# Moving the third chunk of the shared expert's output into the routed-tile loop, with its PSUM bank, its waits and the tile schedule

A Trainium2 kernel in raw Bass, reviewed for correctness before it was run.

## The reference

~~~python
import numpy as np
import jax
import jax.numpy as jnp
def _softmax(x, axis=-1):
    return jax.nn.softmax(x, axis=axis)
def _gelu(x):
    return jax.nn.gelu(x, approximate=True)
def _silu(x):
    return jax.nn.silu(x)
def _sigmoid(x):
    return jax.nn.sigmoid(x)
def _layernorm(x, axis=-1, eps=1e-05):
    m = jnp.mean(x, axis=axis, keepdims=True)
    v = jnp.var(x, axis=axis, keepdims=True)
    return (x - m) / jnp.sqrt(v + eps)
def _scatter_add(tgt, idx, src, axis=0):
    return tgt.at[idx].add(src)
def _segment_sum(src, seg, n):
    return jax.ops.segment_sum(src, seg, n)
kernel_name = 'mk_decoder_postln_d1_seqx_r8_6158b8'
def setup_inputs(seed: int=0):
    np.random.seed(seed)
    _w = jnp.asarray
    def _rec_inputs():
        import jax
        import jax.numpy as jnp
        _rk = jax.random.key(seed)
        x = -0.0002928 + 1 * jax.random.normal(jax.random.fold_in(_rk, 1), (32, 64, 128), jnp.float32)
        _lenS = 64 - jax.random.randint(jax.random.fold_in(_rk, 7), (32,), 0, max(1, 64 // 4) + 1, jnp.int32)
        _lenS2 = 64 - jax.random.randint(jax.random.fold_in(_rk, 8), (32,), 0, max(1, 64 // 4) + 1, jnp.int32)
        _ctx_1024P = jax.random.normal(jax.random.fold_in(_rk, 11), (32, 16, 128), jnp.float32)
        _ctx_1024c = jax.random.dirichlet(jax.random.fold_in(_rk, 511), 0.3 * jnp.ones((16,), jnp.float32), (32, 64))
        _ctx_1024t = jnp.einsum('bsk,bkd->bsd', _ctx_1024c, _ctx_1024P)
        _ctx_1024t = _ctx_1024t * jax.lax.rsqrt(jnp.mean(jnp.square(_ctx_1024t)) + 1e-12) * 0.953939
        ctx_1024 = -1.39393e-06 + 0.999914 * (_ctx_1024t + 0.3 * jax.random.normal(jax.random.fold_in(_rk, 611), (32, 64, 128), jnp.float32))
        return (x, ctx_1024)
    x, ctx_1024 = _rec_inputs()
    def _L0_attn_setup():
        import jax, jax.numpy as jnp
        import numpy as np
        NUM_HEADS = 16
        CHUNK_SIZE = 64
        NEG_INF = -1000000000.0
        def chunk_mask(seq_len, chunk_size):
            idx = jnp.arange(seq_len)
            cid = idx // chunk_size
            future = idx[None, :] > idx[:, None]
            diff_chunk = cid[None, :] != cid[:, None]
            return future & diff_chunk
        key = jax.random.key(seed)
        k1, k2, k3 = jax.random.split(key, 3)
        S, B, E = (256, 2, 128)
        x = jax.random.normal(k1, (S, B, E), dtype=jnp.float32)
        in_proj_w = jax.random.normal(k2, (3 * E, E), dtype=jnp.float32) * E ** (-0.5)
        in_proj_b = jnp.zeros((3 * E,), dtype=jnp.float32)
        out_proj_w = jax.random.normal(k3, (E, E), dtype=jnp.float32) * E ** (-0.5)
        out_proj_b = jnp.zeros((E,), dtype=jnp.float32)
        return {'x': x, 'in_proj_w': in_proj_w, 'in_proj_b': in_proj_b, 'out_proj_w': out_proj_w, 'out_proj_b': out_proj_b}
    _L0_attn_all = _L0_attn_setup()
    _L0_attn_in = {k: v for k, v in _L0_attn_all.items() if k in ('in_proj_w', 'in_proj_b', 'out_proj_w', 'out_proj_b')}
    del _L0_attn_all
    def _L0_xattn_setup():
        import jax, jax.numpy as jnp
        import numpy as np
        N, T, HID, H = (2, 256, 128, 16)
        D = HID // H
        key = jax.random.key(seed)
        ks = jax.random.split(key, 11)
        s = 1.0 / np.sqrt(HID)
        return {'q': jax.random.normal(ks[0], (N, T, HID), jnp.float32), 'k': jax.random.normal(ks[1], (N, T, HID), jnp.float32), 'v': jax.random.normal(ks[2], (N, T, HID), jnp.float32), 'Wq': jax.random.normal(ks[3], (HID, HID), jnp.float32) * s, 'bq': jnp.zeros((HID,), jnp.float32), 'Wk': jax.random.normal(ks[4], (HID, HID), jnp.float32) * s, 'bk': jnp.zeros((HID,), jnp.float32), 'Wv': jax.random.normal(ks[5], (HID, HID), jnp.float32) * s, 'bv': jnp.zeros((HID,), jnp.float32), 'Wo': jax.random.normal(ks[6], (HID, HID), jnp.float32) * s, 'bo': jnp.zeros((HID,), jnp.float32)}
    _L0_xattn_all = _L0_xattn_setup()
    _L0_xattn_in = {k: v for k, v in _L0_xattn_all.items() if k in ('Wq', 'bq', 'Wk', 'bk', 'Wv', 'bv', 'Wo', 'bo')}
    del _L0_xattn_all
    def _L0_ffn_setup():
        import jax, jax.numpy as jnp
        import numpy as np
        D_MODEL = 128
        D_FF = 512
        NUM_M = 2
        E_ROUTER = 8 * NUM_M - 1
        D_FF_R = D_FF // NUM_M
        TOP_K = NUM_M * 2 - 1
        B, T = (2, 256)
        def _expert_stack(x, W1, b1, W2, b2):
            h = jax.nn.gelu(jnp.einsum('btd,edf->ebtf', x, W1) + b1[:, None, None, :], approximate=False)
            return jnp.einsum('ebtf,efd->ebtd', h, W2) + b2[:, None, None, :]
        key = jax.random.key(seed)
        ks = jax.random.split(key, 12)
        s = lambda fan_in: 1.0 / np.sqrt(fan_in)
        x = jax.random.normal(ks[0], (B, T, D_MODEL), dtype=jnp.float32)
        sW1 = jax.random.uniform(ks[1], (1, D_MODEL, D_FF), jnp.float32, -s(D_MODEL), s(D_MODEL))
        sb1 = jax.random.uniform(ks[2], (1, D_FF), jnp.float32, -s(D_MODEL), s(D_MODEL))
        sW2 = jax.random.uniform(ks[3], (1, D_FF, D_MODEL), jnp.float32, -s(D_FF), s(D_FF))
        sb2 = jax.random.uniform(ks[4], (1, D_MODEL), jnp.float32, -s(D_FF), s(D_FF))
        rW1 = jax.random.uniform(ks[5], (E_ROUTER, D_MODEL, D_FF_R), jnp.float32, -s(D_MODEL), s(D_MODEL))
        rb1 = jax.random.uniform(ks[6], (E_ROUTER, D_FF_R), jnp.float32, -s(D_MODEL), s(D_MODEL))
        rW2 = jax.random.uniform(ks[7], (E_ROUTER, D_FF_R, D_MODEL), jnp.float32, -s(D_FF_R), s(D_FF_R))
        rb2 = jax.random.uniform(ks[8], (E_ROUTER, D_MODEL), jnp.float32, -s(D_FF_R), s(D_FF_R))
        gW = jax.random.uniform(ks[9], (D_MODEL, E_ROUTER), jnp.float32, -s(D_MODEL), s(D_MODEL))
        gb = jax.random.uniform(ks[10], (E_ROUTER,), jnp.float32, -s(D_MODEL), s(D_MODEL))
        return {'x': x, 'sW1': sW1, 'sb1': sb1, 'sW2': sW2, 'sb2': sb2, 'rW1': rW1, 'rb1': rb1, 'rW2': rW2, 'rb2': rb2, 'gW': gW, 'gb': gb}
    _L0_ffn_all = _L0_ffn_setup()
    _L0_ffn_in = {k: v for k, v in _L0_ffn_all.items() if k in ('sW1', 'sb1', 'sW2', 'sb2', 'rW1', 'rb1', 'rW2', 'rb2', 'gW', 'gb')}
    del _L0_ffn_all
    return {'x': x, 'ctx_1024': ctx_1024, 'L0_attn_in_proj_w': _L0_attn_in['in_proj_w'], 'L0_attn_in_proj_b': _L0_attn_in['in_proj_b'], 'L0_attn_out_proj_w': _L0_attn_in['out_proj_w'], 'L0_attn_out_proj_b': _L0_attn_in['out_proj_b'], 'L0_xattn_Wq': _L0_xattn_in['Wq'], 'L0_xattn_bq': _L0_xattn_in['bq'], 'L0_xattn_Wk': _L0_xattn_in['Wk'], 'L0_xattn_bk': _L0_xattn_in['bk'], 'L0_xattn_Wv': _L0_xattn_in['Wv'], 'L0_xattn_bv': _L0_xattn_in['bv'], 'L0_xattn_Wo': _L0_xattn_in['Wo'], 'L0_xattn_bo': _L0_xattn_in['bo'], 'L0_ffn_sW1': _L0_ffn_in['sW1'], 'L0_ffn_sb1': _L0_ffn_in['sb1'], 'L0_ffn_sW2': _L0_ffn_in['sW2'], 'L0_ffn_sb2': _L0_ffn_in['sb2'], 'L0_ffn_rW1': _L0_ffn_in['rW1'], 'L0_ffn_rb1': _L0_ffn_in['rb1'], 'L0_ffn_rW2': _L0_ffn_in['rW2'], 'L0_ffn_rb2': _L0_ffn_in['rb2'], 'L0_ffn_gW': _L0_ffn_in['gW'], 'L0_ffn_gb': _L0_ffn_in['gb']}
def reference(x, ctx_1024, L0_attn_in_proj_w, L0_attn_in_proj_b, L0_attn_out_proj_w, L0_attn_out_proj_b, L0_xattn_Wq, L0_xattn_bq, L0_xattn_Wk, L0_xattn_bk, L0_xattn_Wv, L0_xattn_bv, L0_xattn_Wo, L0_xattn_bo, L0_ffn_sW1, L0_ffn_sb1, L0_ffn_sW2, L0_ffn_sb2, L0_ffn_rW1, L0_ffn_rb1, L0_ffn_rW2, L0_ffn_rb2, L0_ffn_gW, L0_ffn_gb):
    import jax
    import jax.numpy as jnp
    def _L0_attn_ref(x, in_proj_w, in_proj_b, out_proj_w, out_proj_b):
        import jax, jax.numpy as jnp
        import numpy as np
        NUM_HEADS = 16
        CHUNK_SIZE = 64
        NEG_INF = -1000000000.0
        def chunk_mask(seq_len, chunk_size):
            idx = jnp.arange(seq_len)
            cid = idx // chunk_size
            future = idx[None, :] > idx[:, None]
            diff_chunk = cid[None, :] != cid[:, None]
            return future & diff_chunk
        S, B, E = x.shape
        H = NUM_HEADS
        D = E // H
        qkv = x @ in_proj_w.T + in_proj_b
        q, k, v = jnp.split(qkv, 3, axis=-1)
        q = q.reshape(S, B, H, D)
        k = k.reshape(S, B, H, D)
        v = v.reshape(S, B, H, D)
        scale = 1.0 / jnp.sqrt(jnp.asarray(D, dtype=x.dtype))
        scores = jnp.einsum('sbhd,tbhd->bhst', q * scale, k)
        mask = chunk_mask(S, CHUNK_SIZE)
        scores = jnp.where(mask[None, None, :, :], NEG_INF, scores)
        attn = jax.nn.softmax(scores, axis=-1)
        out = jnp.einsum('bhst,tbhd->sbhd', attn, v).reshape(S, B, E)
        return out @ out_proj_w.T + out_proj_b
    def _L0_xattn_ref(q, k, v, Wq, bq, Wk, bk, Wv, bv, Wo, bo):
        import jax, jax.numpy as jnp
        import numpy as np
        N, T, HID, H = (2, 256, 128, 16)
        D = HID // H
        n, t, _ = q.shape
        qh = (q @ Wq + bq).reshape(n, H, t, D)
        kh = (k @ Wk + bk).reshape(n, H, t, D)
        vh = (v @ Wv + bv).reshape(n, H, t, D)
        scores = jnp.einsum('nhtd,nhsd->nhts', qh, kh) / jnp.sqrt(jnp.float32(HID))
        attn = jax.nn.softmax(scores, axis=1)
        out = jnp.einsum('nhts,nhsd->nhtd', attn, vh).reshape(n, t, H * D)
        return out @ Wo + bo
    def _L0_ffn_ref(x, sW1, sb1, sW2, sb2, rW1, rb1, rW2, rb2, gW, gb):
        import jax, jax.numpy as jnp
        import numpy as np
        D_MODEL = 128
        D_FF = 512
        NUM_M = 2
        E_ROUTER = 8 * NUM_M - 1
        D_FF_R = D_FF // NUM_M
        TOP_K = NUM_M * 2 - 1
        B, T = (2, 256)
        def _expert_stack(x, W1, b1, W2, b2):
            h = jax.nn.gelu(jnp.einsum('btd,edf->ebtf', x, W1) + b1[:, None, None, :], approximate=False)
            return jnp.einsum('ebtf,efd->ebtd', h, W2) + b2[:, None, None, :]
        shared_enc = _expert_stack(x, sW1, sb1, sW2, sb2).sum(0)
        weights = jax.nn.softmax(x @ gW + gb, axis=-1)
        topv, topi = jax.lax.top_k(weights, TOP_K)
        gated = (jax.nn.one_hot(topi, E_ROUTER, dtype=weights.dtype) * topv[..., None]).sum(axis=-2)
        router_out = _expert_stack(x, rW1, rb1, rW2, rb2)
        router_enc = jnp.einsum('ebtd,bte->btd', router_out, gated)
        return shared_enc + router_enc + x
    x = _layernorm(x + _L0_attn_ref(x, L0_attn_in_proj_w, L0_attn_in_proj_b, L0_attn_out_proj_w, L0_attn_out_proj_b), axis=-1)
    x = _layernorm(x + _L0_xattn_ref(x, ctx_1024, ctx_1024, L0_xattn_Wq, L0_xattn_bq, L0_xattn_Wk, L0_xattn_bk, L0_xattn_Wv, L0_xattn_bv, L0_xattn_Wo, L0_xattn_bo), axis=-1)
    x = _layernorm(x + _L0_ffn_ref(x, L0_ffn_sW1, L0_ffn_sb1, L0_ffn_sW2, L0_ffn_sb2, L0_ffn_rW1, L0_ffn_rb1, L0_ffn_rW2, L0_ffn_rb2, L0_ffn_gW, L0_ffn_gb), axis=-1)
    return x
_drawn_inputs = setup_inputs
def setup_inputs(seed=0):
    import zlib
    import numpy as np
    out = dict(_drawn_inputs(seed))
    spreads = {'L0_attn_in_proj_b': (0.0, 0.1),
     'L0_attn_out_proj_b': (0.0, 0.1),
     'L0_xattn_bq': (0.0, 0.712),
     'L0_xattn_bk': (0.0, 0.605),
     'L0_xattn_bv': (0.0, 0.1),
     'L0_xattn_bo': (0.0, 0.1)}
    factors = {'L0_ffn_sb1': 6.415,
     'L0_ffn_sb2': 4.365,
     'L0_ffn_rW1': 2.716,
     'L0_ffn_rb1': 8.0,
     'L0_ffn_rb2': 8.0,
     'L0_ffn_gW': 2.772,
     'L0_ffn_gb': 8.0}
    for name, (base, spread) in spreads.items():
        noise = np.random.default_rng([zlib.crc32(name.encode()), seed]).standard_normal(out[name].shape)
        drawn = base * np.exp(spread * noise) if base else spread * noise
        out[name] = jnp.asarray(drawn.astype(out[name].dtype))
    for name, factor in factors.items():
        out[name] = (out[name] * factor).astype(out[name].dtype)
    return out
~~~

## The kernel before

This version passed the check below.

Parts that the change does not touch are left out, as marked.

~~~python
from contextlib import ExitStack
import concourse.bass as bass
from concourse import mybir
F32 = mybir.dt.float32
I32 = mybir.dt.int32
BF16 = mybir.dt.bfloat16
ALU = mybir.AluOpType
ACT = mybir.ActivationFunctionType
AX_X = mybir.AxisListType.X
P = 128
E = 128
S, B = 32, 64
T = S * B
NG = T // P
NC = 4
D = 8
NP = NG
OCT = 4
PAIRS = 4
EPS = 1e-5
W_Q, W_K, W_V, W_O, X_Q, X_K, X_V, X_O = (i * E for i in range(8))
C_ID = 0
C_HG = 128
C_H4 = 132
C_N2 = 136
C_PAR = 138
C_TRI = 140
C_END = C_TRI + P
R_BO, R_XQ, R_XK, R_XO, R_XV = (i * E for i in range(5))
R_END = 6 * E
NE = 15
FE = 256
NX = NE + 2
TOPK = 3
EW = FE + 2 * E + 2
ROOM = T + P
NT = (TOPK * T + NE * (P - 1)) // P
TABLE = NT + -NT % 4
NB = 8
NS = 5
XW = E + 2
ROWS = NE * ROOM + P
K_IOTA, K_BASE, K_T, K_TP, K_J = 0, NE, 2 * NE, 2 * NE + TABLE, 2 * NE + 2 * TABLE
K_L = K_J + T // P
K_END = K_L + NE * NE
def build(nc, x_t, x_n, ctx_k, ctx_v, w_pack, c_pack, b_col, b_row, e_w, e_b2, g_w, g_b, k_row, dst_rows, out):
    v_scr = nc.dram_tensor("v_scr", [T, E], F32).ap()
    x1_scr = nc.dram_tensor("x1_scr", [T, E], F32).ap()
    x_srt = nc.dram_tensor("x_srt", [ROWS, XW], F32).ap()
    y_tok = nc.dram_tensor("y_tok", [NT * P + TOPK * T, E], F32).ap()
    with ExitStack() as ctx:
        def sb(name, shape, dt=F32):
            return ctx.enter_context(nc.sbuf_tensor(name, shape, dt))
        def sem(name):
            return ctx.enter_context(nc.semaphore(name))
        psum = ctx.enter_context(nc.psum_tensor("psum", [P, 8 * 512], F32))
# ... lines 57 to 231 left out
        s_gatesT = sem("s_gatesT")
        s_acc = sem("s_acc")
        s_shared_psum = sem("s_shared_psum")
        s_h_shared = sem("s_h_shared")
        s_shared_out = sem("s_shared_out")
        s_ln3 = sem("s_ln3")
        s_rstd3 = sem("s_rstd3")
        s_final = sem("s_final")
        s_out = sem("s_out")
        s_ctx = sem("s_ctx")
        s_ctx_proj = sem("s_ctx_proj")
        s_ctx_row = sem("s_ctx_row")
        s_ctx_turned = sem("s_ctx_turned")
        s_k_heads2 = sem("s_k_heads2")
        s_v_pairs = sem("s_v_pairs")
        s_x1_loaded = [sem(f"s_x1_loaded{c}") for c in range(NC)]
        s_x1_turned = sem("s_x1_turned")
        s_x1T = sem("s_x1T")
        s_cq_proj = sem("s_cq_proj")
        s_q_row = sem("s_q_row")
        s_q_turned = sem("s_q_turned")
        s_q_heads2 = sem("s_q_heads2")
        s_q_first = sem("s_q_first")
        s_q_first_v = sem("s_q_first_v")
        s_scores2 = sem("s_scores2")
        s_maxes2 = sem("s_maxes2")
        s_shifted2 = sem("s_shifted2")
        s_exps2 = sem("s_exps2")
        s_inv_sums2 = sem("s_inv_sums2")
        s_probs2 = sem("s_probs2")
        s_out_psum = sem("s_out_psum")
        s_out_cols = sem("s_out_cols")
        s_out_rows = sem("s_out_rows")
        s_o_turned = sem("s_o_turned")
        s_o_rowsT = sem("s_o_rowsT")
        s_cross_proj = sem("s_cross_proj")
        s_x1_biased = sem("s_x1_biased")
        s_ln2 = sem("s_ln2")
        s_rstd2 = sem("s_rstd2")
        s_nmean2 = sem("s_nmean2")
        s_x2 = sem("s_x2")
        block = ctx.enter_context(nc.Block())
        SP = mybir.EngineType.SP
        SCALE1 = float(D) ** -0.5
        SCALE2 = float(E) ** -0.5
        CTX_STEPS = (1, 2, 5, 6)
        V_STEPS = (6, 11)
        CTX_EARLY = 5
        LAST_BANK = (7, 1, 2, 3)
        CHAIN_BANK = (5, 4, 5, 4)
        SHARED_TILES = (10, 16, 22, 25, 28, 31)
        def reload_y(queue, half):
            for c in range(NC):
                for k in range(TOPK):
                    if (c + k) % 2 == half:
                        queue.dma_start(routed_y[k][:, 4 * c:4 * c + 4, :],
                                        y_tok[NT * P:NT * P + TOPK * T, :].rearrange("(k p g) e -> k p g e", g=NG, p=P)[k][:, 4 * c:4 * c + 4, :]
                                        ).then_inc(s_y_loaded[c], 16)
        def shared_bank(k, a):
            return bank[4 + a] if k >= 6 else bank[2 * (k % 2) + a]
        def store(queue, c, ps):
            for j in ps:
                dst = out[8 * j + 2 * c:8 * j + 2 * c + 2, :, :].rearrange("n (h b) e -> b (n h) e", h=2)
                queue.dma_start(dst, acc[j::PAIRS, 4 * c:4 * c + 4, :]).then_inc(s_out, 16)
        @block.sync
        def _(sp):
            sp.dma_start(weights[:, 0:4 * E], w_pack[:, 0:4 * E]).then_inc(s_const, 16)
            for c in range(NC):
                sp.dma_start(xT[:, 512 * c:512 * c + 512], x_t[:, 512 * c:512 * c + 512]).then_inc(s_xT[c], 16)
            sp.dma_start(x_rows[:, :, :], x_n).then_inc(s_x_rows, 16)
            sp.dma_start(weights[:, 4 * E:8 * E], w_pack[:, 4 * E:8 * E]).then_inc(s_ctx, 16)
            sp.dma_start(ctxT_k[:, :, :, :], ctx_k).then_inc(s_ctx, 16)
            sp.dma_start(ctxT_v[:, :, :, :], ctx_v).then_inc(s_ctx, 16)
            def v_stored(c):
                sp.wait_ge(s_v_rows, c + 1)
                sp.dma_start(v_scr.rearrange("(g p) e -> p g e", p=P)[:, 4 * c:4 * c + 4, :],
                             v_rows[:, 4 * c:4 * c + 4, :]).then_inc(s_v_stored[c], 16)
            def v_by_batch(c):
                sp.wait_ge(s_v_stored[c], 16)
                for g in range(4):
                    src = v_scr.rearrange("(b t) e -> t b e", t=S)[:, 16 * c:16 * c + 16, 32 * g:32 * g + 32]
                    sp.dma_start(v_blocks[32 * g:32 * g + 32, 16 * c:16 * c + 16, 32 * g:32 * g + 32],
                                 src).then_inc(s_v_blocks[c], 16)
            v_stored(0)
            v_stored(1)
            sp.wait_ge(s_v_zero, 2)
            v_by_batch(0)
            v_stored(2)
            v_by_batch(1)
            v_stored(3)
            v_by_batch(2)
            v_by_batch(3)
            for c in range(NC):
                sp.wait_ge(s_x1, 4 * c + 4)
                sp.dma_start(x1_scr.rearrange("(g p) e -> p g e", p=P)[:, 4 * c:4 * c + 4, :],
                             x1_pre[:, c % 2, :, :]).then_inc(s_x1_stored[c % 2], 16)
            for c in range(2):
                sp.wait_ge(s_x1_stored[c], 16 * NC // 2)
# ... lines 330 to 363 left out
            for c in range(NC):
                sp.wait_ge(s_final, c + 1)
                if c == NC - 1:
                    sp.wait_ge(s_y_sum, 2 * NC + 1)
                store(sp, c, range(PAIRS if c < NC - 1 else PAIRS // 2))
            sp.wait_ge(s_out, 16 * NC * PAIRS)
        @block.tensor
        def _(pe):
# ... lines 372 to 431 left out
            def proj_ctx(i):
                o, h = i // 2, i % 2
                bk = bank[0]
                if i < CTX_EARLY - 1:
                    bank0_free()
                    bank0_reader[0] = (s_ctx_row, i + 1)
                else:
                    bk = bank[5]
                    if i == CTX_EARLY - 1:
                        pe.wait_ge(s_head_out, NG)
                    else:
                        pe.wait_ge(s_ctx_row, i)
                src = (ctxT_k, ctxT_v)[h]
# ... lines 445 to 448 left out
            def x1_turned(c):
                for j in range(4):
                    pe.wait_ge(s_x1, 4 * c + j + 1)
                    bk = bank[LAST_BANK[j] if c == NC - 1 else 6 + c % 2]
                    mm = pe.transpose(bk[:, P * j:P * j + P], x1_pre[:, c % 2, j, :], ident)
                    if j == 3 or c == NC - 1:
# ... lines 455 to 461 left out
            for i in range(NG + 4):
# ... lines 463 to 480 left out
                if i in CTX_STEPS:
                    proj_ctx(CTX_STEPS.index(i))
                if 4 <= i < NG + 4:
                    out_proj(i - 4)
# ... lines 485 to 498 left out
            def scores2(p):
                o, m = p // PAIRS, 2 * (p % PAIRS)
                if o == 0:
                    pe.wait_ge(s_q_first, 1 if p == 0 else 2)
                    pe.wait_ge(s_q_first_v, 1 if p == 0 else 2)
                else:
                    pe.wait_ge(s_q_heads2, o)
                pe.wait_ge(s_k_heads2, o + 1)
# ... lines 507 to 562 left out
                mm.then_inc(s_x2_turned, 1)
            def logits(c):
                bk = chain_bank(c, (s_logits_shifted, 2 * c + 1))
                for j in range(4):
                    g = 4 * c + j
                    mm = pe.matmul(bk[:, 16 * j:16 * j + NE], x2T[:, P * g:P * g + P], router_w[:, :], start=True, stop=True)
                mm.then_inc(s_logits, 1)
            def ranks(c):
                pe.wait_ge(s_chosen, c + 1)
                bk = chain_bank(c, (s_selected, c + 1))
                for j in range(4):
                    o = bk[:, 16 * j:16 * j + NE]
                    pe.matmul(o, tri[:, :], chosen[:, 4 * c + j, :], start=True, stop=False)
                    for i in range(j):
                        pe.matmul(o, ones[:, :], chosen[:, 4 * c + i, :], start=False, stop=False)
                    mm = pe.matmul(o, ones[:, :], carry[:, c, :], start=False, stop=True)
                if c == NC - 1:
                    mm = pe.matmul(bk[:, 64:64 + NE], ones[:, :], carry[:, NC, :], start=True, stop=True)
                mm.then_inc(s_ranks, 1)
            def gates_turned(c):
                pe.wait_ge(s_gates, c + 1)
                if c == 0:
                    pe.wait_ge(s_out_cols, NP)
                else:
                    pe.wait_ge(s_gatesT, c)
                for j in range(4):
                    mm = pe.transpose(bank[7][0:NE + 1, P * j:P * j + P], gates[:, 4 * c + j, :], ident)
                mm.then_inc(s_gates_turned, 1)
            def shared_in(k):
                c, h = k // 2, k % 2
                if k == 0:
                    pe.wait_ge(s_expert_w, 16)
                if k < 2:
                    pe.wait_ge(s_exps2, NP - 1 + k)
                if k >= 2:
                    pe.wait_ge(s_h_shared, 2 * (k - 1))
                if k == 7:
                    pe.wait_ge(s_h_shared, 14)
                for a in range(2):
                    pe.matmul(shared_bank(k, a), expert_w[:, NE + h, P * a:P * a + P], x2T[:, 512 * c:512 * c + 512],
                              start=True, stop=True).then_inc(s_shared_psum, 1)
            def shared_out(c, j):
                if j == 0:
                    pe.wait_ge(s_h_shared, 4 * c + 4)
                    pe.wait_ge(s_gatesT, c + 1)
                    if c >= 1:
                        pe.wait_ge(s_acc, c)
                o = bank[4 if c == NC - 1 else 6][:, E * j:E * j + E]
                for k in range(2 * c, 2 * c + 2):
                    for a in range(2):
                        pe.matmul(o, h_shared[:, k % 2, a, P * j:P * j + P],
                                  expert_w[:, NE + k % 2, FE + E * a:FE + E * a + E], start=(k % 2 == 0 and a == 0), stop=False)
                mm = pe.matmul(o, gatesT[:, c % 2, P * j:P * j + P], expert_b2[:, :], start=False, stop=True)
                if j == 3:
                    mm.then_inc(s_shared_out, 1)
            pe.wait_ge(s_q_heads, NC)
            pe.wait_ge(s_k_heads, NC)
            pe.wait_ge(s_ctx_row, CTX_EARLY - 1)
            pe.wait_ge(s_exps, NG)
            pe.wait_ge(s_head_out, NG)
            pe.wait_ge(s_x1T, NC)
            proj_cq(0)
            proj_ctx(5)
            proj_cq(1)
            scores2(0)
            scores2(1)
            subtract_max2(0)
            proj_ctx(6)
            subtract_max2(1)
            proj_cq(2)
            scores2(2)
            scores2(3)
            subtract_max2(2)
            weighted2(0)
            scores2(4)
            subtract_max2(3)
            proj_ctx(7)
            weighted2(1)
            subtract_max2(4)
            weighted2(2)
            scores2(5)
            proj_cq(3)
            weighted2(3)
            subtract_max2(5)
            scores2(6)
            scores2(7)
            orow_turned(0)
            out_proj2(0)
            subtract_max2(6)
            weighted2(4)
            subtract_max2(7)
            scores2(8)
            scores2(9)
            weighted2(5)
            subtract_max2(8)
# ... lines 658 to 669 left out
            orow_turned(1)
            scores2(13)
            out_proj2(1)
            subtract_max2(12)
            weighted2(9)
            subtract_max2(13)
            weighted2(10)
            scores2(14)
            scores2(15)
            weighted2(11)
            subtract_max2(14)
            subtract_max2(15)
            x2_turned(1)
            weighted2(12)
            orow_turned(2)
            logits(1)
            out_proj2(2)
            weighted2(13)
            weighted2(14)
            weighted2(15)
            ranks(1)
            gates_turned(0)
            shared_in(0)
            orow_turned(3)
            x2_turned(2)
            out_proj2(3)
            logits(2)
            shared_in(1)
            x2_turned(3)
            ranks(2)
            gates_turned(1)
            logits(3)
            shared_out(0, 0)
            ranks(3)
            shared_in(2)
            shared_out(0, 1)
            shared_out(0, 2)
            shared_out(0, 3)
            shared_in(3)
            gates_turned(2)
            shared_in(4)
            shared_in(5)
            gates_turned(3)
            shared_out(1, 0)
            shared_out(1, 1)
            shared_out(1, 2)
            shared_out(1, 3)
            shared_out(2, 0)
            shared_out(2, 1)
            shared_out(2, 2)
            shared_out(2, 3)
            def tile_turned(t):
                pe.wait_ge(s_x_tile[t % NB], 16 * (t // NB + 1))
                if t >= 2:
                    pe.wait_ge(s_x_tileT, t - 1)
                pe.transpose(bank[t % 2][:, 0:P], x_tile[:, t % NB, 0:E], ident).then_inc(s_tile_turned, 1)
            def tile_in(t):
                pe.wait_ge(s_x_tileT, t + 1)
                pe.wait_ge(s_staged, t + 1)
                if t >= 2:
                    pe.wait_ge(s_h_tile, t - 1)
                for a in range(2):
                    mm = pe.matmul(bank[2 + t % 2][:, P * a:P * a + P], stage[:, t % NS, P * a:P * a + P],
                                   x_tileT[:, t % 2, :], start=True, stop=True)
                mm.then_inc(s_tile_psum, 1)
            def tile_out(t):
                pe.wait_ge(s_h_tile, t + 1)
                if t >= 2:
                    pe.wait_ge(s_y_tile, t - 1)
                for a in range(2):
                    mm = pe.matmul(bank[6 + t % 2][:, 0:E], h_tile[:, t % 2, a, :],
                                   stage[:, t % NS, FE + E * a:FE + E * a + E], start=(a == 0), stop=(a == 1))
                mm.then_inc(s_tile_out, 1)
            pe.wait_ge(s_h_shared, 4 * (NC - 1))
            pe.wait_ge(s_ends, 2)
            pe.wait_ge(s_slots, NC)
            for i in range(NT + 2):
                if i < NT:
                    tile_turned(i)
                if 1 <= i < NT + 1:
                    tile_in(i - 1)
                if i == 2:
                    pe.wait_ge(s_acc, NC - 1)
                    pe.wait_ge(s_gatesT, NC)
                if i >= 2:
                    tile_out(i - 2)
                if i in SHARED_TILES[0:2]:
                    shared_in(6 + SHARED_TILES.index(i))
                if i in SHARED_TILES[2:]:
                    shared_out(NC - 1, SHARED_TILES.index(i) - 2)
            pe.wait_ge(s_y_tile, NT)
            pe.wait_ge(s_x_tileT, NT)
            for c in range(0, NC, 2):
                pe.wait_ge(s_y_loaded[c], 16 * TOPK)
                for k in range(2):
                    mm = pe.matmul(bank[c], ident, routed_y[k][:, 4 * c:4 * c + 4, :].rearrange("p g e -> p (g e)"),
                                   start=(k == 0), stop=(k == 1))
                mm.then_inc(s_y12, 1)
        @block.scalar
        def _(act):
            act.dma_start(consts[:, :], c_pack).then_inc(s_const, 16)
            act.dma_start(bias_cols[:, :], b_col).then_inc(s_const, 16)
            act.dma_start(bias_rows[:, :], b_row.partition_broadcast(P)).then_inc(s_bias_rows, 16)
            act.dma_start(expert_b2[:, :], e_b2).then_inc(s_small, 16)
            act.dma_start(router_w[:, :], g_w).then_inc(s_small, 16)
            act.dma_start(router_b[:, :], g_b.partition_broadcast(P)).then_inc(s_small, 16)
            act.dma_start(row_consts[:, :], k_row.partition_broadcast(P)).then_inc(s_small, 16)
            act.dma_start(result_rows[:, :], dst_rows).then_inc(s_small, 16)
            def q_masked(c):
                act.wait_ge(s_q_proj, c + 1)
                if c >= 2:
                    act.wait_ge(s_scores, 4 * (c - 1))
                for h in range(4):
                    a = act.activation(q_heads[:, c % 2, :, 32 * h:32 * h + 32],
                                       bank[0][:, :].rearrange("p (b s) -> p b s", s=S), ACT.Identity,
                                       bias=bias_q_masked[:, h:h + 1], scale=m_hg[:, h:h + 1])
                a.then_inc(s_q_heads, 1)
            def k_masked(c):
                act.wait_ge(s_k_proj, c + 1)
                if c >= 2:
                    act.wait_ge(s_scores, 4 * (c - 1))
                for h in range(4):
                    a = act.activation(k_heads[:, c % 2, h, :], bank[1][:, :], ACT.Identity, bias=bias_k_masked[:, h:h + 1],
                                       scale=m_h4[:, h:h + 1])
                a.then_inc(s_k_heads, 1)
            def exps(g):
                act.wait_ge(s_shifted, g + 1)
                if g >= 3:
                    act.wait_ge(s_probs_turned, g - 2)
                act.activation(probs[:, g % 3, :], bank[2 + g % 2][:, :], ACT.Exp, scale=SCALE1).then_inc(s_exps, 1)
            def u_out(g):
                act.wait_ge(s_head_psum, g + 1)
                if g >= 2:
                    act.wait_ge(s_attn_proj, g - 1)
# ... lines 804 to 842 left out
            for i in range(NG + 3):
                if i < NG:
                    exps(i)
                if i == 0:
                    v_out(NC - 1)
                if i - 2 in CTX_STEPS and CTX_STEPS.index(i - 2) % 2 == 0:
                    k_masked2(CTX_STEPS.index(i - 2) // 2)
                if i % 4 == 0 and i // 4 + 1 < NC:
                    q_masked(i // 4 + 1)
# ... lines 852 to 857 left out
                if i in V_STEPS:
                    v_apart(V_STEPS.index(i))
            x1T_by_octet(NC - 2)
            x1T_by_octet(NC - 1)
# ... lines 862 to 999 left out
            for i in range(NT + 1):
# ... lines 1001 to 1009 left out
                if i >= 1:
# ... lines 1011 to 1014 left out
                    act.activation(y_tile[:, t % NB, :], bank[6 + t % 2][:, 0:E], ACT.Copy,
                                   scale=x_tile[:, t % NB, E:E + 1]).then_inc(s_y_tile, 1)
                if i in SHARED_TILES[0:2]:
                    shared_gelu(6 + SHARED_TILES.index(i))
            for k in range(NB):
                act.wait_ge(s_y_scattered[k], 16 * ((NT + NB - 1 - k) // NB))
            reload_y(act, 1)
            for c in range(NC):
                act.wait_ge(s_rstd3, 4 * c + 4)
                for g in range(4 * c, 4 * c + (4 if c < NC - 1 else 2)):
                    ins = act.activation(acc[:, g, :], acc[:, g, :], ACT.Identity, bias=nmean3[:, g:g + 1],
                                         scale=rstd3[:, g:g + 1])
# ... lines 1027 to 1031 left out
        def _(dve):
# ... lines 1033 to 1042 left out
            def ctx_out(i):
                o, h = i // 2, i % 2
                dve.wait_ge(s_ctx_proj, i + 1)
                if i >= 2:
                    dve.wait_ge(s_ctx_turned, i - 1)
                bk = bank[0] if i < CTX_EARLY - 1 else bank[5]
                if h == 0:
                    dve.tensor_tensor(ctx_row[:, 0, :].rearrange("p (j h d) -> p j h d", j=16, h=4),
                                      bk.rearrange("p (h j d) -> p j h d", h=4, j=16),
                                      bias_rows[:, R_XK:R_XK + E].rearrange("p (j d) -> p j d", d=D).unsqueeze(2)
                                      .broadcast_to([P, 16, 4, D]), ALU.add).then_inc(s_ctx_row, 1)
                else:
                    dve.tensor_tensor(ctx_row[:, 1, :].rearrange("p (k d j) -> p k d j", k=2, d=D),
                                      bk.rearrange("p (k j d) -> p k d j", k=2, d=D),
                                      bias_rows[:, R_XV:R_XV + 2 * E].rearrange("p (j d) -> p d j", d=D).unsqueeze(1)
                                      .broadcast_to([P, 2, D, 32]), ALU.add).then_inc(s_ctx_row, 1)
            def ctx_turned(i):
                o, h = i // 2, i % 2
                dve.wait_ge(s_ctx_row, i + 1)
                if o >= 2:
                    if h == 0:
                        dve.wait_ge(s_k_heads2, o - 1)
                    else:
                        dve.wait_ge(s_v_pairs, o - 1)
                dve.transpose((kT, v_turned)[h][:, o % 2, :], ctx_row[:, h, :]).then_inc(s_ctx_turned, 1)
# ... lines 1068 to 1109 left out
            for i in range(NG + 2):
# ... lines 1111 to 1120 left out
                if i in CTX_STEPS:
                    ctx_out(CTX_STEPS.index(i))
                if i - 1 in CTX_STEPS:
                    ctx_turned(CTX_STEPS.index(i - 1))
                if i >= 8 and i % 4 == 0:
                    ln1_added(i // 4 - 2)
# ... lines 1127 to 1221 left out
                routed(ins)
                for g in range(4):
                    ins = dve.max_index(top_experts[:, g, :], route_in[:, g, NE:NE + 8], route_in[:, g, 0:NE])
                routed(ins)
                o4 = one_hot[:, :, :, :]
                routed(dve.tensor_tensor(o4, row_consts[:, K_IOTA:K_IOTA + NE].unsqueeze(1).unsqueeze(1).broadcast_to([P, 4, TOPK, NE]),
                                         top_experts[:, :, 0:TOPK].unsqueeze(3).broadcast_to([P, 4, TOPK, NE]), ALU.is_equal))
                with nc.allow_low_precision(reason="zeros and ones"):
                    routed(dve.tensor_reduce(chosen[:, 4 * c:4 * c + 4, :], o4.rearrange("p g k e -> p g e k"), AX_X, ALU.add))
                with nc.allow_low_precision(reason="small whole numbers"):
                    routed(dve.tensor_reduce(chosen_sum[:, :], chosen[:, 4 * c:4 * c + 4, :].rearrange("p g e -> p e g"), AX_X, ALU.add))
                    dve.tensor_tensor(carry[:, c + 1, :], carry[:, c, :], chosen_sum[:, :], ALU.add).then_inc(s_chosen, 1)
                dve.tensor_tensor(route_exp[:, :, :], route_in[:, :, 0:NE + TOPK],
                                  route_in[:, :, NE:NE + 1].broadcast_to([P, 4, NE + TOPK]), ALU.subtract).then_inc(s_logits_shifted, 1)
            def route_slots(c):
                dve.wait_ge(s_ranks, c + 1)
                dve.tensor_tensor(selected[:, :, :].rearrange("p (g k) e -> p g k e", k=TOPK), one_hot[:, :, :, :],
                                  bank[CHAIN_BANK[c]][:, 0:64].rearrange("p (g e) -> p g e", e=16)[:, :, 0:NE]
                                  .unsqueeze(2).broadcast_to([P, 4, TOPK, NE]), ALU.mult).then_inc(s_selected, 1)
                dve.wait_ge(s_selected, c + 1)
                with nc.allow_low_precision(reason="whole numbers below 2**24"):
                    dve.tensor_reduce(slot[:, 12 * c:12 * c + 12], selected[:, :, :], AX_X, ALU.add).then_inc(s_slots, 1)
            def route_gates(c):
                lsc = logit_sum[:, 4 * c:4 * c + 4]
                gate = payloads[:, 4 * c:4 * c + 4, :, E]
                dve.wait_ge(s_logit_exps, c + 1)
                routed(dve.tensor_reduce(lsc, route_exp[:, :, 0:NE], AX_X, ALU.add))
                routed(dve.reciprocal(lsc, lsc))
                dve.tensor_tensor(gate, route_exp[:, :, NE:NE + TOPK], lsc.unsqueeze(2).broadcast_to([P, 4, TOPK]),
                                  ALU.mult).then_inc(s_payload_gates, 1)
                routed(dve.tensor_tensor(route_in[:, :, 0:NE], route_exp[:, :, 0:NE], lsc.unsqueeze(2).broadcast_to([P, 4, NE]), ALU.mult))
                dve.tensor_tensor(gates[:, 4 * c:4 * c + 4, 0:NE], route_in[:, :, 0:NE], chosen[:, 4 * c:4 * c + 4, :],
                                  ALU.mult).then_inc(s_gates, 1)
            dve.tensor_copy(tri[:, :], consts[:, C_TRI:C_TRI + P]).then_inc(s_router_ready, 1)
            dve.memset(ones[:, :], 1.0).then_inc(s_router_ready, 1)
            dve.memset(gates[:, :, NE:NE + 1], 1.0)
            dve.memset(pad[:, :], 0.0).then_inc(s_router_ready, 1)
            dve.wait_ge(s_small, 80)
            dve.tensor_scalar(carry[:, 0, :], row_consts[:, K_BASE:K_BASE + NE], 1.0 / P, None, ALU.mult).then_inc(s_router_ready, 1)
            dve.wait_ge(s_head_psum, NG)
            dve.tensor_copy(payloads[:, :, :, E + 1].bitcast(I32),
                            result_rows[:, 0:NG * TOPK].rearrange("p (g k) -> p g k", k=TOPK)).then_inc(s_router_ready, 1)
            dve.wait_ge(s_router_ready, 5)
            def shared_result(c):
                dve.wait_ge(s_shared_out, c + 1)
                dve.scalar_tensor_tensor(out=acc[:, 4 * c:4 * c + 4, :],
                                         in0=x2[:, 4 * c:4 * c + 4, :], scalar=2.0,
                                         in1=bank[4 if c == NC - 1 else 6].rearrange("p (g e) -> p g e", e=E),
                                         op0=ALU.mult, op1=ALU.add).then_inc(s_acc, 1)
            q_out(0)
            q_turned(0)
            q_masked_first(slice(0, 2))
            q_masked_first(slice(2, 8))
            ctx_out(5)
            head_max(0)
            q_out(1)
            head_max(1)
            q_turned(1)
            ctx_out(6)
            head_sum(0)
            q_out(2)
            head_max(2)
            head_sum(1)
            head_max(3)
            ctx_turned(5)
            head_sum(2)
            head_max(4)
            q_turned(2)
            head_sum(3)
            ctx_turned(6)
            ctx_out(7)
            head_sum(4)
            head_max(5)
            ctx_turned(7)
            o_turned(0)
            q_out(3)
            head_max(6)
            head_max(7)
            head_sum(5)
            ln2_stats(0)
            head_sum(6)
            ln2_mean(0)
            q_turned(3)
            head_max(8)
            head_max(9)
            head_sum(7)
            head_sum(8)
            route_top(0)
            head_max(10)
            route_gates(0)
            route_slots(0)
            head_sum(9)
            head_max(11)
            o_turned(1)
            head_sum(10)
# ... lines 1317 to 1347 left out
            NJ = T // P
            routed(dve.tensor_tensor(table_room[:, 0:NE * NJ].rearrange("p (e j) -> p e j", j=NJ),
                                     counts[0:1, :].unsqueeze(2).broadcast_to([1, NE, NJ]),
                                     row_consts[0:1, K_J:K_J + NJ].unsqueeze(1).broadcast_to([1, NE, NJ]), ALU.is_gt))
            routed(dve.tensor_reduce(tiles_of[0:1, :], table_room[:, 0:NE * NJ].rearrange("p (e j) -> p e j", j=NJ), AX_X, ALU.add))
            routed(dve.tensor_tensor(table_room[:, 0:NE * NE].rearrange("p (e j) -> p e j", j=NE),
                                     tiles_of[0:1, :].unsqueeze(1).broadcast_to([1, NE, NE]),
                                     row_consts[0:1, K_L:K_END].rearrange("p (e j) -> p e j", j=NE), ALU.mult))
            routed(dve.tensor_reduce(counts[0:1, :], table_room[:, 0:NE * NE].rearrange("p (e j) -> p e j", j=NE), AX_X, ALU.add))
            big_te = table_room[:, 0:TABLE * NE].rearrange("p (t e) -> p t e", e=NE)
            routed(dve.tensor_tensor(big_te, counts[0:1, :].unsqueeze(1).broadcast_to([1, TABLE, NE]),
                                     row_consts[0:1, K_T:K_T + TABLE].unsqueeze(2).broadcast_to([1, TABLE, NE]), ALU.is_le))
            routed(dve.tensor_reduce(tile_expert_f[0:1, :], big_te, AX_X, ALU.add))
            routed(dve.tensor_tensor(big_te, big_te, tiles_of[0:1, :].unsqueeze(1).broadcast_to([1, TABLE, NE]), ALU.mult))
            routed(dve.tensor_reduce(tile_row_f[0:1, :], big_te, AX_X, ALU.add))
            routed(dve.scalar_tensor_tensor(out=tile_row_f[0:1, :], in0=tile_row_f[0:1, :], scalar=-float(P),
                                            in1=row_consts[0:1, K_TP:K_TP + TABLE], op0=ALU.mult, op1=ALU.add))
            routed(dve.scalar_tensor_tensor(out=tile_row_f[0:1, :], in0=tile_expert_f[0:1, :], scalar=float(ROOM),
                                            in1=tile_row_f[0:1, :], op0=ALU.mult, op1=ALU.add))
            routed(dve.tensor_scalar(tile_row_f[0:1, :], tile_row_f[0:1, :], float(NE * ROOM), None, ALU.min))
            routed(dve.tensor_copy(t_row[:, :], tile_row_f[0:1, :]))
            dve.tensor_copy(t_expert[:, :], tile_expert_f[0:1, :]).then_inc(s_tables, 1)
            dve.wait_ge(s_tables, 1)
            def expert_staged(t, expert_of):
                if t % 4 == 0:
                    expert_of = nc.values_load_multi_w_load_instructions(
                        t_expert[0:1, t:t + 4], engines=[mybir.EngineType.DVE], min_val=0, max_val=NE,
                        skip_runtime_bounds_check_because="the table counts the experts that end before the tile")[1]
                if t >= NS:
                    dve.wait_ge(s_tile_out, t - NS + 1)
                dve.tensor_copy(stage[:, t % NS, :],
                                expert_w[:, bass.ds(expert_of[t % 4], 1), :].rearrange("p a b -> p (a b)")).then_inc(s_staged, 1)
                return expert_of
            def tile_rows(first):
                n = min(4, NT - first)
                for t in range(first, first + n):
                    dve.wait_ge(s_x_tile[t % NB], 16 * (t // NB + 1))
                dve.tensor_tensor(y_rows[:, first:first + n], x_tile[:, first % NB:first % NB + n, E + 1].bitcast(I32),
                                  result_rows[:, NG * TOPK + first:NG * TOPK + first + n], ALU.max).then_inc(s_y_rows, 1)
            def xinT_out(t):
                dve.wait_ge(s_tile_turned, t + 1)
                if t >= 2:
                    dve.wait_ge(s_tile_psum, t - 1)
                dve.tensor_copy(x_tileT[:, t % 2, :], bank[t % 2][:, 0:P]).then_inc(s_x_tileT, 1)
            expert_of = None
            for t in range(NS):
                expert_of = expert_staged(t, expert_of)
            for c in range(NC - 1):
                shared_result(c)
            for t in range(NT):
                xinT_out(t)
                if t == SHARED_TILES[-1] + 2:
                    shared_result(NC - 1)
                if t % 4 == 1:
                    tile_rows(t - 1)
                if NS <= t + 2 < NT:
                    expert_of = expert_staged(t + 2, expert_of)
            third_at, sum_at = (1, 2, 4, 6), (3, 5, 7, 8)
            def third_added(c):
                dve.wait_ge(s_y_loaded[c], 16 * TOPK)
                dve.wait_ge(s_acc, NC)
                dve.tensor_tensor(acc[:, 4 * c:4 * c + 4, :], acc[:, 4 * c:4 * c + 4, :],
                                  routed_y[2][:, 4 * c:4 * c + 4, :], ALU.add).then_inc(s_y_sum, 1)
            def sum_stats(c):
                dve.wait_ge(s_y_sum, third_at[c])
                if c % 2 == 0:
                    dve.wait_ge(s_y12, c // 2 + 1)
                    two = bank[c].rearrange("p (g e) -> p g e", e=E)
                else:
                    dve.wait_ge(s_y3, c // 2 + 1)
                    two = routed_y[0][:, 4 * c:4 * c + 4, :]
                dve.tensor_tensor(acc[:, 4 * c:4 * c + 4, :], acc[:, 4 * c:4 * c + 4, :], two, ALU.add).then_inc(s_y_sum, 1)
                dve.wait_ge(s_y_sum, sum_at[c])
                for j in range(4):
                    ins = dve.bn_stats(bn3[:, 4 * c + j, :], acc[:, 4 * c + j, :])
                ins.then_inc(s_ln3, 1)
                dve.wait_ge(s_ln3, 2 * c + 1)
                for j in range(4):
                    ins = dve.bn_aggr(mean_var3[:, 4 * c + j, :], bn3[:, 4 * c + j, :])
                ins.then_inc(s_ln3, 1)
            third_added(0)
            third_added(1)
            sum_stats(0)
            third_added(2)
            sum_stats(1)
            third_added(3)
            sum_stats(2)
            sum_stats(3)
            dve.wait_ge(s_rstd3, 4 * NC)
            for g in range(NG - 2, NG):
                ins = dve.tensor_scalar(acc[:, g, :], acc[:, g, :], rstd3[:, g:g + 1], nmean3[:, g:g + 1],
                                        ALU.mult, ALU.add)
            ins.then_inc(s_y_sum, 1)
        @block.gpsimd
        def _(pool):
            pool.memset(v_blocks[:, B // 2:B, :].rearrange("p b e -> p (b e)"), 0.0).then_inc(s_v_zero, 1)
            pool.memset(minus_half[:, :], -0.5)
            pool.wait_ge(s_x_rows, 16)
            pool.wait_ge(s_bias_rows, 16)
# ... lines 1447 to 1581 left out
def kernel(**inputs):
# ... lines 1583 to 1587 left out
    args = [nc.dram_tensor(n, a.shape, mybir.dt.from_np(a.dtype), kind="ExternalInput").ap()
            for n, a in arrays.items()]
    out = nc.dram_tensor("out", (S, B, E), F32, kind="ExternalOutput").ap()
# ... lines 1591 to 1594 left out
~~~

## The change

The shared expert's second layer for chunk 2 used to run as a block before the routed-tile loop, so the first routed tiles waited for it. The change spreads its four pieces over tiles 2, 5, 8 and 11 and accumulates them in bank 4, because banks 6 and 7 belong to `tile_out` inside the loop. The wait before the first `tile_out` drops to the two chunks that still use bank 6. The last chunk's steps move four tiles later, and the Vector engine picks up chunk 2's result two tiles after its last piece.

~~~diff
--- before.py
+++ after.py
@@ -278,9 +278,10 @@
         V_STEPS = (6, 11)
         CTX_EARLY = 5
         LAST_BANK = (7, 1, 2, 3)
         CHAIN_BANK = (5, 4, 5, 4)
-        SHARED_TILES = (10, 16, 22, 25, 28, 31)
+        SHARED_TILES = (14, 20, 26, 29, 32, 35)
+        LATE_TILES = (2, 5, 8, 11)
         def reload_y(queue, half):
             for c in range(NC):
                 for k in range(TOPK):
                     if (c + k) % 2 == half:
@@ -606,9 +607,9 @@
                     pe.wait_ge(s_h_shared, 4 * c + 4)
                     pe.wait_ge(s_gatesT, c + 1)
                     if c >= 1:
                         pe.wait_ge(s_acc, c)
-                o = bank[4 if c == NC - 1 else 6][:, E * j:E * j + E]
+                o = bank[4 if c >= 2 else 6][:, E * j:E * j + E]
                 for k in range(2 * c, 2 * c + 2):
                     for a in range(2):
                         pe.matmul(o, h_shared[:, k % 2, a, P * j:P * j + P],
                                   expert_w[:, NE + k % 2, FE + E * a:FE + E * a + E], start=(k % 2 == 0 and a == 0), stop=False)
@@ -713,12 +714,8 @@
             shared_out(1, 0)
             shared_out(1, 1)
             shared_out(1, 2)
             shared_out(1, 3)
-            shared_out(2, 0)
-            shared_out(2, 1)
-            shared_out(2, 2)
-            shared_out(2, 3)
             def tile_turned(t):
                 pe.wait_ge(s_x_tile[t % NB], 16 * (t // NB + 1))
                 if t >= 2:
                     pe.wait_ge(s_x_tileT, t - 1)
@@ -748,12 +745,14 @@
                     tile_turned(i)
                 if 1 <= i < NT + 1:
                     tile_in(i - 1)
                 if i == 2:
-                    pe.wait_ge(s_acc, NC - 1)
+                    pe.wait_ge(s_acc, NC - 2)
                     pe.wait_ge(s_gatesT, NC)
                 if i >= 2:
                     tile_out(i - 2)
+                if i in LATE_TILES:
+                    shared_out(2, LATE_TILES.index(i))
                 if i in SHARED_TILES[0:2]:
                     shared_in(6 + SHARED_TILES.index(i))
                 if i in SHARED_TILES[2:]:
                     shared_out(NC - 1, SHARED_TILES.index(i) - 2)
@@ -1265,9 +1264,9 @@
             def shared_result(c):
                 dve.wait_ge(s_shared_out, c + 1)
                 dve.scalar_tensor_tensor(out=acc[:, 4 * c:4 * c + 4, :],
                                          in0=x2[:, 4 * c:4 * c + 4, :], scalar=2.0,
-                                         in1=bank[4 if c == NC - 1 else 6].rearrange("p (g e) -> p g e", e=E),
+                                         in1=bank[4 if c >= 2 else 6].rearrange("p (g e) -> p g e", e=E),
                                          op0=ALU.mult, op1=ALU.add).then_inc(s_acc, 1)
             q_out(0)
             q_turned(0)
             q_masked_first(slice(0, 2))
@@ -1391,12 +1390,14 @@
                 dve.tensor_copy(x_tileT[:, t % 2, :], bank[t % 2][:, 0:P]).then_inc(s_x_tileT, 1)
             expert_of = None
             for t in range(NS):
                 expert_of = expert_staged(t, expert_of)
-            for c in range(NC - 1):
+            for c in range(NC - 2):
                 shared_result(c)
             for t in range(NT):
                 xinT_out(t)
+                if t == LATE_TILES[-1] + 2:
+                    shared_result(2)
                 if t == SHARED_TILES[-1] + 2:
                     shared_result(NC - 1)
                 if t % 4 == 1:
                     tile_rows(t - 1)
~~~

## The check

The check is the build for the chip, then a run in the instruction-level simulator with its race detector on. The run must end, and the outputs must be finite and agree with the reference within bounds. The ways it can end:

A. it passes
B. a data race: two accesses to the same memory (SBUF, PSUM or DRAM) that nothing orders, a PSUM bank conflict among them
C. a semaphore race: a wait that different increments can meet, or an increment or clear that is not ordered with a wait and can change what the wait sees
D. deadlock or hang: instructions wait on each other for ever, whether the build finds the cycle, the simulator stops, or the run times out
E. NaN or inf turns up in an output or on the way
F. wrong values: finite, but they differ from the reference by more than the check allows
G. a read of memory that was never written or still holds another tile's data, or an access out of bounds
H. the build refuses the kernel: no space, an operand or instruction that the hardware rules do not allow, or a check of the builder such as low-precision accumulation
I. the chip stops the program with an error

## The review, before the run

**Bank map in the tile loop.** `tile_turned` uses banks 0 and 1, `tile_in` banks 2 and 3, and `tile_out` banks 6 and 7. `shared_in(6)` and `shared_in(7)` use `bank[4 + a]`, so banks 4 and 5. `shared_out(3)` uses bank 4, and after the change so does `shared_out(2)`. Bank 4 therefore has a new sequence:
- PE writes chunk 2 at i = 2, 5, 8, 11.
- DVE reads it in `shared_result(2)`.
- PE overwrites it in `shared_in(6)`.

**Bank 4, entry.** The last earlier users are `logits` and `ranks` of chunk 3. `pe.wait_ge(s_slots, NC)` and `s_ends` come before the loop. By i = 2, PE has also waited for `xinT_out(0)`, which DVE issues after its table work. Safe.

**Bank 4, from chunk 2 to `shared_in(6)`. This place deserves the least trust.** `SHARED_TILES[0]` is 14, so PE issues `shared_in(6)` at i = 14. DVE issues `shared_result(2)` at t = `LATE_TILES[-1] + 2` = 13, after `xinT_out(13)`. PE's waits up to that matmul are:
- `tile_turned(14)`: `s_x_tileT >= 13`, and the load of tile 14.
- `tile_in(13)`: `s_x_tileT >= 14`, met by `xinT_out(13)`, which DVE issues before `shared_result(2)`. Also `s_staged >= 14`, met by `expert_staged(13)` at t = 11, and `s_h_tile >= 12`.
- `tile_out(12)`: `s_h_tile >= 13` and `s_y_tile >= 11`, both ScalarE work on older tiles.
- `shared_in(6)`: `s_h_shared >= 10`, already covered by the wait for 12 before the loop.

None of these needs `s_acc >= 3` or any DVE event after `shared_result(2)`. The first such events are `tile_rows(12)`, `expert_staged(15)` and `xinT_out(14)`. PE first needs `xinT_out(14)` at i = 15, one trip too late.

The load of tile 14 cannot supply the order either. `tile_rows(12)` itself waits for loads 12 to 15, so load 14 cannot depend on it.

Once `xinT_out(13)` completes, DVE reads 512 columns of bank 4 while PE does two small steps and then writes bank 4 with `start=True`. The `s_acc >= 3` wait sits in `shared_out(3, 0)` at i = 26, after both `shared_in` calls. The old code was covered by `pe.wait_ge(s_acc, NC - 1)` at i = 2, which is now `NC - 2`. The Trainium skill's PSUM page says that a TensorE write and a VectorE access on one bank and quadrant collide.

**Bank 6.** `tile_out(0)` at i = 2 follows `s_acc >= 2`. Only chunks 0 and 1 use bank 6 now. Safe.

**Bank 4, later.** `shared_in(7)` waits `s_h_shared >= 14`. `shared_out(3, 0)` waits `s_h_shared >= 16` and `s_acc >= 3`. Safe.

**Accumulation groups.** Each `shared_out(2, j)` group closes before another step is issued, and the pieces take disjoint columns. A later `start=True` clears bits and leaves finished data alone. Safe.

**`gatesT` and `h_shared`.** Chunk 2 reads `gatesT` slot 0, which chunk 3 does not use. `shared_gelu(6)` must not overwrite `h_shared` before i = 11. Its body is not shown, but its psum input appears only at PE i = 14, after those reads in PE order.

**Deadlock.** NT = 8049 // 128 = 62, so all the steps fit.
- DVE t = 13 needs PE i = 11 and i = 13.
- ScalarE i = 14 needs PE i = 14 and 15.
- PE i = 20 needs ScalarE i = 14, and PE i = 26 needs ScalarE i = 20.
- DVE t = 37 needs PE i = 35.

There is no cycle.

**Counts.** `s_shared_out` and `s_acc` still reach 4, in chunk order, each from one engine. The write and the read of chunk 2 both choose the bank with `4 if c >= 2 else 6`. Shapes and dtypes are unchanged.

Chances: A 8, B 86, C 1, D 1, E 0.5, F 2, G 0.5, H 0.5, I 0.5.

Forecast: B

## The result

The version failed with a data race.

~~~text
PsumBankConflict: PSUM bank conflict (core 0): PE WRITE(psum) and the earlier DVE READ(psum) both use PSUM bank 4, partitions 0-31, and nothing orders them: the earlier instruction is DVE instruction #391 and engine PE is only synchronized with DVE instructions through #390. Two engines may not access one 2048-byte PSUM bank within the same 32-partition quadrant at the same time, reads included and whether or not their bytes overlap (here partitions 0-127 on DVE and 0-127 on PE): the bank is one single-ported RAM per partition and the hardware does not arbitrate. On trn2 the NEFF runs to completion and NRT reports TRAINIUM_NC_ERROR_TYPE_PSUM_COLLISION (NRT_EXEC_COMPLETED_WITH_ERR, code 1004), a colliding read can return corrupted data and a colliding Activation or DVE write is mostly dropped; measured for every pairing of a PE write, an Activation read or write and a DVE read or write in one block, clean across quadrants and across banks. Order the two with a semaphore wait, or put them on different banks. (neuron-cc's scheduler fences such pairs, in a pass concourse does not run; Tile serializes the accesses to each PSUM bank.)
Prior Instruction I-4702 : DVE TensorScalarPtr wait:S[s_shared_out]>=3 out=[dt.float32@x_rows_set+1024:[[2048, 128], [1, 512]]] in=[dt.float32@v_blocks_set+3120:[[8192, 128], [390, 4], [1, 128]], 2, dt.float32@psum_set+2048:[[4096, 128], [1, 512]]] op0=AluOpType.mult reverse0=False op1=AluOpType.add reverse1=False apply_transpose=False is_tensor_scalar_addr=False is_scalar_tensor_tensor=True is_tensor_tensor_scan=False negate_second_output=False  update:S[s_acc]++1
Current Instruction I-2273 :  PE Matmult wait:S[s_h_shared]>=10 out=[dt.float32@psum_set+2048:[[4096, 128], [1, 512]]] in=[dt.float32@ctxT_k_set+1536:[[2048, 128], [1, 512]], dt.float32@expert_w_set+7710:[[8738, 128], [1, 128]]] start_tensor_calc=True stop_tensor_calc=True tile_size=(128, 128) tile_position=(0, 0)  update:S[s_shared_psum]++1
~~~

## The repair

A later version passed the same check. Against the failing version:

~~~diff
--- before.py
+++ after.py
@@ -591,18 +591,20 @@
                 mm.then_inc(s_gates_turned, 1)
             def shared_in(k):
                 c, h = k // 2, k % 2
                 if k == 0:
                     pe.wait_ge(s_expert_w, 16)
                 if k < 2:
                     pe.wait_ge(s_exps2, NP - 1 + k)
                 if k >= 2:
                     pe.wait_ge(s_h_shared, 2 * (k - 1))
+                if k == 6:
+                    pe.wait_ge(s_acc, NC - 1)
                 if k == 7:
                     pe.wait_ge(s_h_shared, 14)
                 for a in range(2):
                     pe.matmul(shared_bank(k, a), expert_w[:, NE + h, P * a:P * a + P], x2T[:, 512 * c:512 * c + 512],
                               start=True, stop=True).then_inc(s_shared_psum, 1)
             def shared_out(c, j):
                 if j == 0:
                     pe.wait_ge(s_h_shared, 4 * c + 4)
                     pe.wait_ge(s_gatesT, c + 1)
~~~

## Why

The fault is an ordering gap on PSUM bank 4, between the Vector engine's read of chunk 2's shared result and PE's next write of that bank.

**What the change did**

- `o = bank[4 if c >= 2 else 6]` and the matching `in1=bank[4 if c >= 2 else 6]` moved chunk 2's accumulation and read from bank 6 to bank 4.
- `shared_in(6)` already wrote bank 4, because `shared_bank` returns `bank[4 + a]` for `k >= 6`.
- The wait at `i == 2` fell from `NC - 1` (3) to `NC - 2` (2). With the old value PE could not issue its first `tile_out`, or anything after it, until all three reads were done.

**Order of events**

1. `LATE_TILES = (2, 5, 8, 11)`, so the last piece, `shared_out(2, 3)`, is issued in PE trip 11. It raises `s_shared_out` to 3.
2. `LATE_TILES[-1] + 2` is 13. In DVE trip 13, `xinT_out(13)` comes first and `shared_result(2)` directly after it. Its completion raises `s_acc` from 2 to 3.
3. `SHARED_TILES[0]` is 14, so PE issues `shared_in(6)` in trip 14. The newest DVE event that trip waits for is in `tile_in(13)`, which asks `s_x_tileT >= 14`. `xinT_out(13)` meets that.
4. `shared_in(6)` itself waits only for `s_h_shared >= 2 * (6 - 1) = 10`. The wait for 12 before the loop has already covered that.

So PE knows that DVE has finished up to the copy just before `shared_result(2)`, and nothing later. The message says the same: the read is DVE instruction #391, and PE is synchronized "through #390".

Both instructions can be identified from the message. The DVE one waits `S[s_shared_out]>=3` and updates `s_acc`. The PE one waits `S[s_h_shared]>=10` and updates `s_shared_psum`. Both name `psum_set+2048`, which at 512 fp32 per bank is the start of bank 4.

The wait that would order them, `pe.wait_ge(s_acc, c)` with c = 3, sits in `shared_out(3, 0)`. That runs at trip 26, after both `shared_in` calls of the loop.

**The repair**

The lines that remove the fault are `if k == 6:` and `pe.wait_ge(s_acc, NC - 1)`. Only `shared_result` is shown to increment `s_acc`, once per chunk and in order on one engine. The value 3 therefore means that chunk 2's read has completed. The wait precedes both matmuls of `shared_in(6)`.

This cures the fault. It adds the missing read-before-overwrite order, which covers both the simultaneous access and a loss of chunk 2's result before DVE has read it.

The wait adds no cycle. `shared_result(2)` needs `shared_out(2, 3)` from PE trip 11, and the `xinT_out(13)` in front of it needs the transpose from PE trip 13. Both come before trip 14 in PE's order. The later version ran to the end and passed.

The repair has no other lines. The new schedules, the move to bank 4 and the lower wait at `i == 2` all stayed, so none of them needed undoing.

Putting `NC - 1` back at `i == 2` would not have been a repair (not run). That wait stands before the first `shared_out(2, ...)` in PE's order, and the third `s_acc` increment depends on all four of those pieces. PE would wait for its own later work.

**Not settled**

The message reports that no order exists. It does not show that the two accesses overlapped in time, or that any value came out wrong.

## On a chip

Yes, it can do harm whenever the two accesses overlap. The Trainium skill's PSUM page says that a TensorE write and a VectorE read on one bank and quadrant are not arbitrated, that the run ends with status 1004 and that the read mostly returns wrong data. By the code, a late read could also find `shared_in(6)`'s values in place of chunk 2's; no chip run is shown, so how often either would happen is open.

## The review in hindsight

The review named the right letter and the exact pair. The step that decided it was listing every wait on PE's path to `shared_in(6)` in trip 14. It found the newest DVE event to be `xinT_out(13)`, one instruction before `shared_result(2)`. The message's #390 and #391 agree with that.

It also compared the old guard, `pe.wait_ge(s_acc, NC - 1)`, with the new one, and noticed that the remaining `s_acc >= 3` wait comes only at i = 26.

It went on to close an indirect route. `tile_rows(12)` waits for loads 12 to 15, so the load of tile 14 cannot depend on `tile_rows(12)` or on DVE work after it.

One claim reached a little past the lines shown. "None of these needs `s_acc >= 3`" also covers the ScalarE and load steps, most of which are left out, and one of those could in principle have waited on `s_acc` itself. The tool confirmed that none supplied the order.

## What to carry to other kernels

When an accumulator moves to another PSUM bank, list every later writer of the new bank and find the wait that proves the last read has completed. When a wait is lowered, write down every later reuse that its old value protected and find a new guard for each. A wait on the reading engine's instruction just before the read does not cover the read: the writer needs a wait that cannot be met before the read has completed, such as one on the semaphore that the read itself increments. A later wait, such as the one in `shared_out(3, 0)` here, does not protect what its engine issues before it.
